# A change to a kernel

A Trainium2 kernel in raw Bass. Each change is traced through the code before it is run; then its result is given, and at the end why.

## The inputs

The reference program's inputs, by name, type and shape:

~~~text
L0_attn_x: float32 [2, 1024, 128]
L0_attn_ln_scale: float32 [128]
L0_attn_ln_bias: float32 [128]
L0_attn_wq: float32 [128, 128]
L0_attn_wk: float32 [128, 128]
L0_attn_wv: float32 [128, 128]
L0_ffn_gate_W: float32 [128, 8]
L0_ffn_W1: float32 [8, 128, 64]
L0_ffn_b1: float32 [8, 64]
L0_ffn_W2: float32 [8, 64, 128]
L0_ffn_b2: float32 [8, 128]
L0_ffn_Ws1: float32 [128, 64]
L0_ffn_bs1: float32 [64]
L0_ffn_Ws2: float32 [64, 128]
L0_ffn_bs2: float32 [128]
L0_ffn_route_scale: float32 []
L1_attn_Wq: float32 [128, 1024]
L1_attn_Wk: float32 [128, 512]
L1_attn_Wv: float32 [128, 512]
L1_attn_Wo: float32 [1024, 128]
L1_ffn_scale: float32 [128]
L1_ffn_gate_w: float32 [16, 128]
L1_ffn_gate_b: float32 [16]
L1_ffn_mlp1_w: float32 [16, 256, 128]
L1_ffn_mlp1_b: float32 [16, 256]
L1_ffn_mlp2_w: float32 [16, 128, 128]
L1_ffn_mlp2_b: float32 [16, 128]
~~~

## The kernel

This version passes the check below. Parts that the changes do not touch are left out, as marked.

~~~python
import math
from contextlib import ExitStack
import concourse.bass as bass
from concourse import mybir
F32 = mybir.dt.float32
BF16 = mybir.dt.bfloat16
F32R = mybir.dt.float32r
ALU = mybir.AluOpType
ACT = mybir.ActivationFunctionType
AX_X = mybir.AxisListType.X
P = 128
B, S, D = 2, 1024, 128
T = B * S
NT = T // P
TB = S // P
CH = 512
NCH = T // CH
H0, HD0 = 16, 8
# ... lines 19 to 22 left out
E0, K0, F0 = 8, 2, 64
E1, K1, F1 = 16, 4, 128
ALPHA, LIMIT = 1.702, 7.0
LOW, HIGH = -3.0e38, 3.0e38
SCALE0 = 1.0 / 128.0 ** 0.5
def wait_from(engine, sem, count):
    if not isinstance(count, int) or count > 0:
        engine.wait_ge(sem, count)
# ... lines 31 to 33 left out
    def __init__(self, engine, sem):
        self.engine, self.sem, self.n = engine, sem, 0
    def after(self, instruction):
        self.n += 1
        instruction.then_inc(self.sem, 1)
        self.engine.wait_ge(self.sem, self.n)
class Moments:
    def __init__(self, sb, name):
        self.raw = sb(f"{name}_raw", [P, NT, 6])
        self.both = sb(f"{name}_both", [P, NT, 2])
        self.of_root = sb(f"{name}_of_root", [P, NT])
        self.root = sb(f"{name}_root", [P, NT])
        self.inverse = sb(f"{name}_inverse", [P, NT])
        self.mean, self.variance = self.both[:, :, 0], self.both[:, :, 1]
def find_moments(dve, chain, src, moments):
    for tile in range(NT):
        last = dve.bn_stats(moments.raw[:, tile, :], src[:, tile, :])
    chain.after(last)
    for tile in range(NT):
        last = dve.bn_aggr(moments.both[:, tile, :], moments.raw[:, tile, :])
    chain.after(last)
def normalise(dve, chain, dst, src, moments, eps, root_asked, root_given, turn, ready=None):
# ... lines 56 to 60 left out
        last = dve.tensor_scalar(dst[:, tile, :], src[:, tile, :], moments.both[:, tile, 0:1], moments.inverse[:, tile:tile + 1],
                                 ALU.subtract, ALU.mult)
# ... lines 63 to 66 left out
def take_root(act, moments, root_asked, root_given, turn):
    act.wait_ge(root_asked, turn + 1)
    act.activation(moments.root[:, :], moments.of_root[:, :], ACT.Sqrt).then_inc(root_given, 1)
def transpose_tiles(pe, dst_bank, src, identity, chunk):
# ... lines 71 to 76 stand in the diff
UNITS0 = B * H0
TILES = TB
LEAD = 2 * TILES - 1
RING = 2
SCORES = 3
PROBS = 4
VALUE = HD0 + 1
# ... lines 84 to 99 left out
def ring_uses():
    yield from ring_before()
    for u in range(UNITS0):
# ... lines 103 to 109 stand in the diff
            return ctx.enter_context(nc.sbuf_tensor(name, shape, dt))
        def ps(name, shape):
# ... lines 112 to 118 stand in the diff
        first_inverse = sb("l0_first_inverse", [P, NT])
        w_qkv = sb("l0_w_qkv", [P, 3, D])
        affineT = sb("l0_affineT", [P, 2])
        parts = [sb("l0_q_parts", [P, 3, T], BF16), sb("l0_k_parts", [P, 3, T], BF16)]
        rest = sb("l0_rest", [P, 4, CH])
# ... lines 124 to 126 left out
        fold = sb("fold", [P, 2, VALUE])
        probs = sb("probs", [P, PROBS, 2, CH])
        heads = [sb(f"heads{i}", [P, CH]) for i in range(2)]
        inverse = sb("inverse", [P, 2, TB])
# ... lines 131 to 133 left out
        max_bank = [ps(f"max_bank{i}", [P, 2, CH]) for i in range(RING)]
        score_bank = [ps(f"score_bank{i}", [P, CH]) for i in range(SCORES)]
        summed = ps("summed", [P, CH])
        spare = score_bank + [summed]
# ... lines 138 to 140 left out
        w_in = sem("w_in")
        dve_step, root_asked, root_given = sem("dve_step"), sem("root_asked"), sem("root_given")
        normed_ready, tr_ready, tr_out = sem("normed_ready"), sem("tr_ready"), sem("tr_out")
        qk_ready, hi_ready, rest_ready = sem("qk_ready"), sem("hi_ready"), sem("rest_ready")
        mid_ready, lo_ready = sem("mid_ready"), sem("lo_ready")
        v_ready, v_out = sem("v_ready"), sem("v_out")
        first_out = sem("first_out")
        parts_out = [sem(f"parts_out{b}") for b in range(B)]
        rope_in, ones_set, residual_step = sem("rope_in"), sem("ones_set"), sem("residual_step")
        loaded = [sem(f"loaded{i}") for i in range(STACKS)]
        shift_in = [sem(f"shift_in{i}") for i in range(2)]
        staged, padded_set, fold_set = sem("staged"), sem("padded_set"), sem("fold_set")
# ... lines 153 to 161 stand in the diff
        def unit(i):
            b, which, half = i // NCH, i // CB % 2, i % CB
            c = b * CB + half
# ... lines 165 to 167 left out
        with nc.Block() as block:
            @block.sync
            def _(sp):
# ... lines 171 to 222 left out
                sp.wait_ge(first_out, 16 * 6)
                load_first()
                send_parts(0)
                sp.wait_ge(parts_out[0], 16 * 2)
                for x in range(2):
# ... lines 228 to 233 stand in the diff
                    for n in range(3) if u == 0 else (u + 2,):
                        pair, x = n // 2 + 2, n % 2
                        if pair < NPAIR:
                            if pair >= STACKS and x == 0:
                                sp.wait_ge(score_ready, (pair - STACKS + 1) * 2 * 2 * TB)
# ... lines 239 to 247 stand in the diff
                    for x in range(2):
                        pool.memset(stack[x * ROW + ROW // 2:(x + 1) * ROW, :], 1.0).then_inc(ones_set, 1)
# ... lines 250 to 258 left out
                for i in range(2 * NCH):
                    which, c, cols = unit(i)
                    pool.wait_ge(mid_ready, i + 1)
                    pool.tensor_tensor(parts[which][:, 2, cols], rest[:, i % 4, :], parts[which][:, 1, cols],
                                       ALU.subtract).then_inc(lo_ready, 1)
                def stage(pair):
                    if pair >= 2:
                        pool.wait_ge(used, (pair - 1) * 2 * GROUPS)
# ... lines 267 to 272 stand in the diff
                stage(1)
                scale, bias = (affine[:, i, :].unsqueeze(1).broadcast_to([P, NT, D]) for i in range(2))
                pool.tensor_tensor(normed[:, :, :], normed[:, :, :], scale, ALU.mult).then_inc(residual_step, 1)
                pool.wait_ge(residual_step, 1)
                pool.tensor_tensor(normed[:, :, :], normed[:, :, :], bias, ALU.add).then_inc(residual_step, 1)
                pool.wait_ge(residual_step, 2)
# ... lines 279 to 284 stand in the diff
                def find(b):
                    of = slice(b * TB, (b + 1) * TB)
# ... lines 287 to 330 left out
                def split(u, place):
# ... lines 332 to 337 left out
                    dve.scalar_tensor_tensor(out=shift[:, u % 2, 1, :], in0=mT, scalar=-1.0, in1=shift[:, u % 2, 0, :],
                                             op0=ALU.mult, op1=ALU.subtract).then_inc(freed, 1)
                def divide(u, place):
                    pair, half = divmod(u, 2)
                    dve.wait_ge(filled, place + 1)
                    tv = max_bank[place % RING][:, 0, 0:4 * 2 * VALUE].rearrange("p (c x w) -> p c x w", c=4, w=VALUE)
                    inv = inverse[:, u % 2, :].rearrange("p (c x) -> p c x", c=4)
                    dve.reciprocal(inv, tv[:, :, :, HD0]).then_inc(inverse_ready, 1)
# ... lines 346 to 351 stand in the diff
                        search(n, PLACE[use])
                    if what == "turn":
                        split(n, PLACE[use])
# ... lines 355 to 367 left out
                    take_rest(i)
# ... lines 369 to 374 stand in the diff
                def roots(b):
                    of = slice(b * TB, (b + 1) * TB)
                    for i in range(2):
                        act.wait_ge(root_asked, 2 * b + i + 1)
                        act.activation(moments.root[:, of], moments.of_root[:, of], ACT.Sqrt).then_inc(root_given, 1)
                def take_turned(c):
                    act.wait_ge(tr_ready, c + 1)
                    act.activation(normedT[:, c * CH:(c + 1) * CH], spare[c][:, :], ACT.Identity, scale=affineT[:, 0:1],
                                   bias=affineT[:, 1:2]).then_inc(tr_out, 1)
# ... lines 384 to 413 left out
                for step in range(UNITS0 * TB):
# ... lines 415 to 418 left out
                    for x in range(2):
                        e = 2 * step + x
                        act.wait_ge(score_ready, e + 1)
# ... lines 422 to 427 stand in the diff
                def turn_in(c):
                    pe.wait_ge(normed_ready, c + 1)
                    transpose_tiles(pe, spare[c], normed, t.identity[:, :], c).then_inc(tr_ready, 1)
                def project(i):
                    which, c, cols = unit(i)
                    pe.wait_ge(tr_out, c + 1 if i < 4 else max(c, i - 4) + 1)
# ... lines 434 to 489 left out
                def use(u, g):
# ... lines 491 to 495 left out
                    pe.wait_ge(prob_ready, 2 * (u * TB + 2 * g + 2))
                    for slot in range(4):
                        k, x = 2 * g + slot // 2, slot % 2
# ... lines 499 to 504 stand in the diff
                    def next_scores(count):
                        for _ in range(count):
# ... lines 507 to 523 left out
                    use(u, 0)
                    next_place()
# ... lines 526 to 536 stand in the diff
                pe.wait_ge(w_in, 16 * NW)
# ... lines 538 to 554 left out
def choose(dve, chain, padded, experts, chosen, top, wanted, marked):
    for tile in range(NT):
        last = dve.max(out=top[:, tile, :], in_=padded[:, tile, 0:experts])
    chain.after(last)
    chain.after(dve.tensor_copy(wanted[:, :, 0:chosen], top[:, :, 0:chosen]))
    for tile in range(NT):
        last = dve.match_replace(out=marked[:, tile, :], in_to_replace=wanted[:, tile, :],
                                 in_values=padded[:, tile, :], imm_value=HIGH)
    chain.after(last)
    chain.after(dve.tensor_scalar(marked[:, :, 0:experts], marked[:, :, 0:experts], HIGH, None, ALU.is_equal))
def split_weights(dve, chain, weight, parts, rest):
    chain.after(dve.tensor_copy(parts[:, :, 0, :], weight))
# ... lines 567 to 576 stand in the diff
            return ctx.enter_context(nc.sbuf_tensor(name, shape, dt))
        def ps(name, shape, dt=F32):
# ... lines 579 to 684 stand in the diff
                    chain.after(dve.tensor_copy(weightT[:, cols], part_bank[:, :]))
# ... lines 686 to 715 stand in the diff
                    if m < NP0:
# ... lines 717 to 760 stand in the diff
                    wait_from(pe, added, c)
# ... lines 762 to 799 stand in the diff
NB = len(BLOCKS)
# ... lines 801 to 811 left out
    yield "use", tile
# ... lines 813 to 854 left out
    ctx = ExitStack()
    with ctx:
        def sb(name, shape, dt=F32):
            return ctx.enter_context(nc.sbuf_tensor(name, shape, dt))
        def ps(name, shape):
            return ctx.enter_context(nc.psum_tensor(name, shape, F32))
        def sem(name):
            return ctx.enter_context(nc.semaphore(name))
        normed = sb("a1_normed", [P, NT, D])
        moments = Moments(sb, "a1_token")
        inT = [sb(f"a1_inT{i}", [P, T], F32R) for i in range(2)]
# ... lines 866 to 879 left out
        weight = sb("a1_weight", [P, 4, QB])
        inverse = sb("a1_inverse", [P, 4, QB])
        part = sb("a1_part", [P, 2, QB, D])
        mask16, identity16 = sb("a1_mask16", [P, P], BF16), sb("a1_identity16", [P, P], BF16)
        scores = [ps(f"a1_scores{i}", [P, S]) for i in range(2)]
        turn_bank = [ps(f"a1_turn{i}", [P, CH]) for i in range(2)]
        sum_bank, proj_bank = ps("a1_sum", [P, CH]), ps("a1_proj", [P, CH])
        first_banks = [proj_bank] + turn_bank + [sum_bank]
        DIRECT = 4
        dve_step, root_asked, root_given = sem("dve_step"), sem("root_asked"), sem("root_given")
        normed_ready, tr_ready, tr_out = sem("normed_ready"), sem("tr_ready"), sem("tr_out")
# ... lines 891 to 893 left out
        w_in, wo_in, cast_ready = sem("w_in"), sem("wo_in"), sem("cast_ready")
# ... lines 895 to 897 left out
        score_ready, lowest_ready, prob_ready = sem("score_ready"), sem("lowest_ready"), sem("prob_ready")
        turn_ready, used = sem("turn_ready"), sem("used")
        taken = [sem("taken_by_vector"), sem("taken_by_scalar")]
        heads_ready, out_ready, out_taken, added = sem("heads_ready"), sem("out_ready"), sem("out_taken"), sem("added")
# ... lines 902 to 982 left out
                def load(g):
                    sp.dma_start(w_whole[:, 0:GQ, :].rearrange("p q d -> p (q d)"), d["L1_attn_Wq"][:, bass.ds(g * (GQ * D1), GQ * D1)]).then_inc(w_in, 16)
                    sp.dma_start(w_whole[:, GQ, :], d["L1_attn_Wk"][:, bass.ds(g * D1, D1)]).then_inc(w_in, 16)
                    sp.dma_start(w_whole[:, GQ + 1, :], d["L1_attn_Wv"][:, bass.ds(g * D1, D1)]).then_inc(w_in, 16)
# ... lines 987 to 1200 left out
def layer1_mixture(nc, t, d, out):
    pad = E1 + 8 - K1
# ... lines 1203 to 1207 left out
    QT = CH // P
    OWN = 3
    HID, DOWN, GATED = 3, 3, 4
    ctx = ExitStack()
    with ctx:
        def sb(name, shape, dt=F32):
            return ctx.enter_context(nc.sbuf_tensor(name, shape, dt))
        def ps(name, shape, dt=F32):
            return ctx.enter_context(nc.psum_tensor(name, shape, dt))
        def sem(name):
            return ctx.enter_context(nc.semaphore(name))
        normed = sb("m1_normed", [P, NT, D])
        in_part = [sb(f"m1_inT{i}", [P, T], F32R) for i in range(2)]
        moments = Moments(sb, "m1_token")
# ... lines 1222 to 1224 left out
        gate_w, gate_b = sb("m1_gate_w", [P, E1]), sb("m1_gate_b", [P, E1])
        gate_part = [sb(f"m1_gate_part{i}", [P, E1], F32R) for i in range(2)]
        w1 = sb("m1_w1", [P, E1, F1])
        w1_part = [sb(f"m1_w1_part{i}", [P, E1, F1], F32R) for i in range(2)]
        w2 = sb("m1_w2", [P, E1, D])
        b1, b2 = sb("m1_b1", [P, E1]), sb("m1_b2", [E1, D])
        padded = sb("m1_padded", [P, NT, pad])
        marked = sb("m1_marked", [P, NT, pad])
        top, wanted = sb("m1_top", [P, NT, 8]), sb("m1_wanted", [P, NT, 8])
        weight, powers = sb("m1_weight", [P, NT, E1]), sb("m1_powers", [P, NT, E1])
        side = sb("m1_side", [P, NT, E1])
        total = sb("m1_total", [P, 2, NT])
        weightT = sb("m1_weightT", [E1, T])
        gated = sb("m1_gated", [P, GATED, CH])
        scaled = sb("m1_scaled", [P, 2, D])
        hid_bank = [ps(f"m1_hid{i}", [P, CH]) for i in range(HID)]
        down_bank = [ps(f"m1_down{i}", [P, QT, D]) for i in range(DOWN)]
        turn_bank = ps("m1_turn", [P, CH])
        gate_bank = ps("m1_gate", [P, NT, E1])
        w_in, dve_step, root_asked, root_given = sem("w_in"), sem("dve_step"), sem("root_asked"), sem("root_given")
        up_in = [sem(f"up_in{i}") for i in range(GROUPS)]
        down_in = [sem(f"down_in{i}") for i in range(GROUPS)]
        low_set, gate_split, w_split = sem("low_set"), sem("gate_split"), sem("w_split")
        normed_ready, tr_ready, tr_high, tr_low = sem("normed_ready"), sem("tr_ready"), sem("tr_high"), sem("tr_low")
        residual_ready, gate_ready = sem("residual_ready"), sem("gate_ready")
        exp_asked, exp_given, weight_ready = sem("exp_asked"), sem("exp_given"), sem("weight_ready")
        wT_ready, wT_out = sem("wT_ready"), sem("wT_out")
        hid_ready, glu_ready, clamped = sem("hid_ready"), sem("glu_ready"), sem("clamped")
        down_ready, summed, scaled_ready, added = sem("down_ready"), sem("summed"), sem("scaled_ready"), sem("added")
        stored = sem("stored")
        NW = 5
        ROUTED = [slice(0, QT), slice(QT, NT)]
# ... lines 1257 to 1267 left out
                def load(dst, src):
                    sp.dma_start(dst, src).then_inc(w_in, 16)
# ... lines 1270 to 1492 left out
                def turn_in(c):
                    pe.wait_ge(normed_ready, c + 1)
                    if c == 1:
                        pe.wait_ge(wT_out, 1)
                    if c >= 2:
                        pe.wait_ge(tr_low, c)
                    transpose_tiles(pe, turn_bank, normed, t.identity[:, :], c).then_inc(tr_ready, 1)
                def gate(r):
                    pe.wait_ge(tr_high, ROUTED[r].stop // QT)
                    pe.wait_ge(tr_low, ROUTED[r].stop // QT)
                    for tile in range(ROUTED[r].start, ROUTED[r].stop):
                        cols = slice(tile * P, (tile + 1) * P)
                        pe.matmul(gate_bank[:, tile, :], in_part[0][:, cols], gate_part[0][:, :], start=True, stop=False)
                        pe.matmul(gate_bank[:, tile, :], in_part[0][:, cols], gate_part[1][:, :], start=False, stop=False)
                        last = pe.matmul(gate_bank[:, tile, :], in_part[1][:, cols], gate_part[0][:, :], start=False, stop=True)
                    last.then_inc(gate_ready, 1)
# ... lines 1509 to 1566 left out
def two_layers(nc, d, out):
    t = Tensors()
    ctx = ExitStack()
    with ctx:
        def sb(name, shape, dt=F32):
            return ctx.enter_context(nc.sbuf_tensor(name, shape, dt))
        t.x = sb("x", [P, NT, D])
        t.identity = sb("identity", [P, P])
        t.mask32 = sb("mask32", [P, P])
        t.rope = sb("rope", [P, 4, S])
        t.parts_dram = [nc.dram_tensor(f"{name}_parts", (3, B * P, S), BF16, kind="Internal").ap() for name in ("q", "k")]
# ... lines 1578 to 1585 stand in the diff
    import numpy as np
    f32 = np.float32
    half = (np.arange(0, D1, 2, dtype=f32) / f32(D1)).astype(f32)
# ... lines 1589 to 1592 left out
    scale = f32(1.0) / np.sqrt(f32(D1))
    rope = np.stack([cos * scale, sin * scale, cos, sin]).astype(f32)
    spread0 = np.zeros((3, E0, E0 * F0 // P, P), f32)
# ... lines 1596 to 1626 left out
~~~

## The check

Each version is built for the chip and then run in the instruction-level simulator with its race detector on. The run must end, and the outputs must be finite and agree with the reference within bounds. A version can fail by a data race, a semaphore race, a deadlock, NaN or inf, wrong values, a read of memory that it has not written, or a refusal by the build. The simulator fills memory that was never written with NaN and refuses most reads of bytes that still belong to an earlier tile.

## Change 1, to the kernel above

~~~diff
--- before.py
+++ after.py
@@ -71,6 +71,103 @@
     for c in range(CH // P):
         last = pe.transpose(dst_bank[:, c * P:(c + 1) * P], src[:, chunk * (CH // P) + c, :], identity)
     return last
+class FirstMixture:
+    def __init__(self, nc, ctx):
+        def sb(name, shape, dt=F32):
+            return ctx.enter_context(nc.sbuf_tensor(name, shape, dt))
+        self.NP, self.NU, self.pad = E0 * F0 // P, E0 * F0 // P + 1, E0 + 8 - K0
+        self.inT = sb("m0_inT", [P, T])
+        self.moments = Moments(sb, "m0_token")
+        self.gate_w = sb("m0_gate_w", [P, E0])
+        self.route = sb("m0_route", [P, 1])
+        self.w1 = sb("m0_w1", [P, self.NP, 2, F0])
+        self.ws1 = sb("m0_ws1", [P, P])
+        self.w2 = sb("m0_w2", [P, self.NP, D])
+        self.ws2 = sb("m0_ws2", [P, D])
+        self.b1 = sb("m0_b1", [P, self.NU])
+        self.b2x3 = sb("m0_b2x3", [3 * E0, D])
+        self.bs2 = sb("m0_bs2", [P, 1])
+        self.spread32 = sb("m0_spread32", [3 * E0, self.NP, P])
+        self.spread = sb("m0_spread", [3 * E0, self.NP, P], BF16)
+        self.identity16 = sb("m0_identity16", [P, P], BF16)
+        self.padded = sb("m0_padded", [P, NT, self.pad])
+        self.marked = sb("m0_marked", [P, NT, self.pad])
+        self.top, self.wanted = sb("m0_top", [P, NT, 8]), sb("m0_wanted", [P, NT, 8])
+        self.weight = sb("m0_weight", [P, NT, E0])
+        self.rest = sb("m0_rest", [P, NT, E0])
+        self.total = sb("m0_total", [P, 2, NT])
+        self.parts = sb("m0_parts", [P, NT, 3, E0], BF16)
+    def loads(self, t, d):
+        yield self.gate_w[:, :], d["L0_ffn_gate_W"]
+        yield self.route[:, :], d["L0_ffn_route_scale"].partition_broadcast(P)
+        yield self.w1[:, :, :, :].rearrange("p m e f -> p (m e) f"), d["L0_ffn_W1"].rearrange("e d f -> d e f")
+        yield self.ws1[:, 0:F0], d["L0_ffn_Ws1"]
+        yield self.w2[:, :, :], d["L0_ffn_W2"].rearrange("(m e) f d -> (e f) m d", e=2)
+        yield self.ws2[0:F0, :], d["L0_ffn_Ws2"]
+        yield self.b1[:, 0:self.NP], d["L0_ffn_b1"]
+        yield self.b1[0:F0, self.NP:self.NU], d["L0_ffn_bs1"]
+        for i in range(3):
+            yield self.b2x3[i * E0:(i + 1) * E0, :], d["L0_ffn_b2"]
+        yield self.bs2[:, :], d["L0_ffn_bs2"]
+        yield self.spread32[:, :, :], d["spread0"]
+        yield t.mask32[:, :], d["mask"]
+    def find_moments(self, dve, chain, x, b):
+        tiles = range(b * TB, (b + 1) * TB)
+        for tile in tiles:
+            last = dve.bn_stats(self.moments.raw[:, tile, :], x[:, tile, :])
+        chain.after(last)
+        for tile in tiles:
+            last = dve.bn_aggr(self.moments.both[:, tile, :], self.moments.raw[:, tile, :])
+        chain.after(last)
+        of = slice(b * TB, (b + 1) * TB)
+        return dve.tensor_scalar(self.moments.of_root[:, of], self.moments.variance[:, of], 1e-5, None, ALU.add)
+    def give_root(self, act, b):
+        of = slice(b * TB, (b + 1) * TB)
+        return act.activation(self.moments.root[:, of], self.moments.of_root[:, of], ACT.Sqrt)
+    def normalise(self, dve, chain, normed, x, b):
+        of = slice(b * TB, (b + 1) * TB)
+        chain.after(dve.reciprocal(self.moments.inverse[:, of], self.moments.root[:, of]))
+        for tile in range(b * TB, (b + 1) * TB):
+            last = dve.tensor_scalar(normed[:, tile, :], x[:, tile, :], self.moments.both[:, tile, 0:1],
+                                     self.moments.inverse[:, tile:tile + 1], ALU.subtract, ALU.mult)
+            if tile % 4 == 3:
+                yield last
+    def gate(self, pe, gate_bank, b):
+        for tile in range(TB):
+            cols = slice((b * TB + tile) * P, (b * TB + tile + 1) * P)
+            last = pe.matmul(gate_bank[:, tile * E0:(tile + 1) * E0], self.inT[:, cols], self.gate_w[:, :], start=True, stop=True)
+        return last
+    def score(self, act, gate_bank, b):
+        of = slice(b * TB, (b + 1) * TB)
+        return act.activation(self.weight[:, of, :], gate_bank[:, 0:TB * E0].rearrange("p (t e) -> p t e", e=E0), ACT.Exp, scale=-1.0)
+    def rank(self, dve, chain, b):
+        of, tiles = slice(b * TB, (b + 1) * TB), range(b * TB, (b + 1) * TB)
+        w = self.weight[:, of, :]
+        chain.after(dve.tensor_scalar(w, w, 1.0, None, ALU.add))
+        chain.after(dve.reciprocal(w, w))
+        chain.after(dve.tensor_scalar(self.padded[:, of, 0:E0], w, self.route[:, 0:1], None, ALU.mult))
+        for tile in tiles:
+            last = dve.max(out=self.top[:, tile, :], in_=self.padded[:, tile, 0:E0])
+        chain.after(last)
+        chain.after(dve.tensor_copy(self.wanted[:, of, 0:K0], self.top[:, of, 0:K0]))
+    def mark(self, dve, chain, b):
+        of, tiles = slice(b * TB, (b + 1) * TB), range(b * TB, (b + 1) * TB)
+        for tile in tiles:
+            last = dve.match_replace(out=self.marked[:, tile, :], in_to_replace=self.wanted[:, tile, :],
+                                     in_values=self.padded[:, tile, :], imm_value=HIGH)
+        chain.after(last)
+        chain.after(dve.tensor_scalar(self.marked[:, of, 0:E0], self.marked[:, of, 0:E0], HIGH, None, ALU.is_equal))
+    def weigh(self, dve, chain, b):
+        of = slice(b * TB, (b + 1) * TB)
+        w, rest = self.weight[:, of, :], self.rest[:, of, :]
+        chain.after(dve.tensor_tensor(w, self.padded[:, of, 0:E0], self.marked[:, of, 0:E0], ALU.mult))
+        chain.after(dve.tensor_tensor(self.total[:, 0, of], self.top[:, of, 0], self.top[:, of, 1], ALU.add))
+        chain.after(dve.reciprocal(self.total[:, 1, of], self.total[:, 0, of]))
+        chain.after(dve.tensor_tensor(w, w, self.total[:, 1, of].unsqueeze(2).broadcast_to([P, TB, E0]), ALU.mult))
+        chain.after(dve.tensor_copy(self.parts[:, of, 0, :], w))
+        chain.after(dve.tensor_tensor(rest, w, self.parts[:, of, 0, :], ALU.subtract))
+        chain.after(dve.tensor_copy(self.parts[:, of, 1, :], rest))
+        return dve.tensor_tensor(self.parts[:, of, 2, :], rest, self.parts[:, of, 1, :], ALU.subtract)
 STACKS = 4
 ROW = 64
 VW = 32
@@ -103,7 +200,7 @@
         yield from filter(None, ring_of_unit(u))
     yield "fold", UNITS0 - 1
 PLACE = {use: i for i, use in enumerate(ring_uses())}
-def layer0(nc, t, d):
+def layer0(nc, t, d, m0):
     ctx = ExitStack()
     with ctx:
         def sb(name, shape, dt=F32):
@@ -112,7 +209,7 @@
             return ctx.enter_context(nc.psum_tensor(name, shape, F32))
         def sem(name):
             return ctx.enter_context(nc.semaphore(name))
-        normed = sb("l0_normed", [P, NT, D])
+        normed = t.normed0
         affine = sb("l0_affine", [P, 2, D])
         normedT = sb("l0_normedT", [P, T])
         moments = Moments(sb, "l0_token")
@@ -153,9 +250,13 @@
         filled, freed, joined, high_ready = sem("filled"), sem("freed"), sem("joined"), sem("high_ready")
         score_ready, prob_ready, used = sem("score_ready"), sem("prob_ready"), sem("used")
         heads_ready, inverse_ready = sem("heads_ready"), sem("inverse_ready")
+        mix_set, mix_in, mix_normed, mix_turned = sem("mix_set"), sem("mix_in"), sem("mix_normed"), sem("mix_turned")
+        mix_taken, mix_gate, mix_scored = sem("mix_taken"), sem("mix_gate"), sem("mix_scored")
+        mix_asked, mix_given = sem("mix_asked"), sem("mix_given")
         NW = 8
         CB = NCH // B
         GROUPS = TB // 2
+        SPARE = (PLACE["fold", UNITS0 - 2] + 1) % RING
         LOADS = [4] + [12] * (NPAIR - 1)
         def loads_by(pair):
             return 16 * sum(LOADS[p] for p in range(pair % STACKS, pair + 1, STACKS))
@@ -228,6 +329,8 @@
                     load_head(1, x)
                 send_parts(1)
                 subtract(0)
+                mixture_loads = list(m0.loads(t, d))
+                sp.wait_ge(mix_set, 5)
                 for u in range(UNITS0):
                     if u + 1 < UNITS0:
                         subtract(u + 1)
@@ -239,9 +342,14 @@
                             if pair == NPAIR // B and x == 0:
                                 sp.wait_ge(parts_out[1], 16 * 2)
                             load_head(pair, x)
-                    if u == 0:
-                        sp.dma_start(t.rope[:, :, :], d["rope"].rearrange("a p s -> p a s")).then_inc(rope_in, 16)
-                sp.wait_ge(rope_in, 16)
+                    if u in range(4, 12):
+                        table, half = divmod(u - 4, 2)
+                        sp.dma_start(t.rope[:, table, half * CH:(half + 1) * CH], d["rope"][table, :, half * CH:(half + 1) * CH]).then_inc(rope_in, 16)
+                    if u in range(12, 19):
+                        for dst, src in mixture_loads[2 * (u - 12):2 * (u - 12) + 2]:
+                            sp.dma_start(dst, src).then_inc(mix_in, 16)
+                sp.wait_ge(rope_in, 16 * 8)
+                sp.wait_ge(mix_in, 16 * len(mixture_loads))
             @block.gpsimd
             def _(pool):
                 for stack in k_stack:
@@ -267,6 +375,14 @@
                     width = 2 * TB * HD0
                     src = t.values0[:, pair * width:(pair + 1) * width].rearrange("p (x t w) -> p x t w", x=2, w=HD0)
                     pool.tensor_copy(v_tile[pair % 2][:, :, :, 0:HD0], src).then_inc(staged, 1)
+                pool.memset(m0.padded[:, :, E0:m0.pad], LOW).then_inc(mix_set, 1)
+                pool.memset(m0.wanted[:, :, K0:8], LOW).then_inc(mix_set, 1)
+                pool.memset(m0.ws1[:, F0:P], 0.0).then_inc(mix_set, 1)
+                pool.wait_ge(mix_set, 3)
+                pool.memset(m0.ws2[F0:P, :], 0.0).then_inc(mix_set, 1)
+                pool.wait_ge(mix_set, 4)
+                pool.memset(m0.b1[F0:P, m0.NP:m0.NU], 0.0).then_inc(mix_set, 1)
+                pool.wait_ge(mix_set, 5)
                 pool.wait_ge(padded_set, 4)
                 pool.wait_ge(v_out, NCH)
                 stage(0)
@@ -279,6 +395,9 @@
                 pool.tensor_tensor(t.x[:, :, :], t.x[:, :, :], normed[:, :, :], ALU.add).then_inc(residual_step, 1)
                 for pair in range(2, NPAIR):
                     stage(pair)
+                pool.wait_ge(mix_in, 16 * 14)
+                pool.tensor_copy(m0.spread[:, :, :], m0.spread32[:, :, :])
+                pool.tensor_copy(m0.identity16[:, :], t.identity[:, :])
             @block.vector
             def _(dve):
                 chain = Chain(dve, dve_step)
@@ -346,6 +465,23 @@
                     dve.wait_ge(inverse_ready, u + 1)
                     dst = t.attn0[:, pair * P:(pair + 1) * P].rearrange("p (x f c w) -> p f c x w", x=2, f=2, w=HD0)[:, half, :, :, :]
                     dve.tensor_tensor(dst, tv[:, :, :, 0:HD0], inv.unsqueeze(3).broadcast_to([P, 4, 2, HD0]), ALU.mult).then_inc(freed, 1)
+                def route_in():
+                    chain.after(add_heads(dve, t, 0, 0, H0))
+                    chain.after(add_heads(dve, t, 1, 0, H0 - 4))
+                    m0.find_moments(dve, chain, t.x, 0).then_inc(mix_asked, 1)
+                    dve.wait_ge(mix_given, 1)
+                    for last in m0.normalise(dve, chain, normed, t.x, 0):
+                        last.then_inc(mix_normed, 1)
+                    for c in range(CB):
+                        dve.wait_ge(mix_turned, c + 1)
+                        dve.tensor_copy(m0.inT[:, c * CH:(c + 1) * CH], max_bank[SPARE][:, c, :]).then_inc(mix_taken, 1)
+                def route():
+                    chain.after(add_heads(dve, t, 1, H0 - 4, H0 - 2))
+                    dve.wait_ge(mix_in, 16 * 14)
+                    dve.wait_ge(mix_scored, 1)
+                    m0.rank(dve, chain, 0)
+                    m0.mark(dve, chain, 0)
+                    chain.after(m0.weigh(dve, chain, 0))
                 def take_ring(use):
                     what, n = use
                     if what == "search":
@@ -369,6 +505,10 @@
                 for c in range(NCH):
                     take_values(c)
                 for use in ring_uses():
+                    if use == ("fold", UNITS0 - 2):
+                        route_in()
+                    if use == ("fold", UNITS0 - 1):
+                        route()
                     take_ring(use)
             @block.scalar
             def _(act):
@@ -422,6 +562,12 @@
                         act.activation(probs[:, step % PROBS, x, :], score_bank[e % SCORES][:, :], ACT.Exp, scale=SCALE0).then_inc(prob_ready, 1)
                     if k == 1 and u >= 1:
                         take(u - 1)
+                    if u == UNITS0 - 2 and k == TB - 1:
+                        act.wait_ge(mix_asked, 1)
+                        m0.give_root(act, 0).then_inc(mix_given, 1)
+                    if u == UNITS0 - 1 and k == 6:
+                        act.wait_ge(mix_gate, 1)
+                        m0.score(act, max_bank[SPARE][:, 0, :], 0).then_inc(mix_scored, 1)
                 take(UNITS0 - 1)
             @block.tensor
             def _(pe):
@@ -499,6 +645,15 @@
                         last = pe.matmul(summed[VW * slot:VW * (slot + 1), :], v_tile[pair % 2][:, x, k, :], probs[:, k % PROBS, x, :],
                                          start=(g == 0), stop=(g == GROUPS - 1), tile_position=(0, VW * slot))
                     last.then_inc(used, 1)
+                def turn_rows():
+                    pe.wait_ge(freed, PLACE["fold", UNITS0 - 2])
+                    for c in range(CB):
+                        pe.wait_ge(mix_normed, c + 1)
+                        transpose_tiles(pe, max_bank[SPARE][:, c, :], normed, t.identity[:, :], c).then_inc(mix_turned, 1)
+                def score_experts():
+                    pe.wait_ge(mix_in, 16 * 14)
+                    pe.wait_ge(mix_taken, CB)
+                    m0.gate(pe, max_bank[SPARE][:, 0, :], 0).then_inc(mix_gate, 1)
                 def unit_of(u):
                     scores = iter(range(2 * TB * u, 2 * TB * (u + 1)))
                     ring = ring_of_unit(u)
@@ -526,11 +681,15 @@
                     next_scores(3)
                     next_place()
                     use(u, 1)
+                    if u == UNITS0 - 1:
+                        turn_rows()
                     next_place()
                     next_scores(2)
                     next_place()
                     next_scores(1)
                     next_place()
+                    if u == UNITS0 - 1:
+                        score_experts()
                     next_scores(2)
                     next_place()
                     use(u, 2)
@@ -567,10 +726,13 @@
     chain.after(dve.tensor_tensor(rest[0], weight, parts[:, :, 0, :], ALU.subtract))
     chain.after(dve.tensor_copy(parts[:, :, 1, :], rest[0]))
     return dve.tensor_tensor(parts[:, :, 2, :], rest[0], parts[:, :, 1, :], ALU.subtract)
-def layer0_mixture(nc, t, d):
-    NP0 = E0 * F0 // P
-    NU = NP0 + 1
-    pad = E0 + 8 - K0
+def add_heads(dve, t, b, first, last):
+    of = slice(first * HD0, last * HD0)
+    half = t.x[:, b * TB:(b + 1) * TB, of].rearrange("p t (h w) -> p h t w", w=HD0)
+    src = t.attn0[:, b * S:(b + 1) * S].rearrange("p (h t w) -> p h t w", h=H0, w=HD0)[:, first:last, :, :]
+    return dve.tensor_tensor(half, half, src, ALU.add)
+def layer0_mixture(nc, t, m0):
+    NP0, NU = m0.NP, m0.NU
     ctx = ExitStack()
     with ctx:
         def sb(name, shape, dt=F32):
@@ -579,106 +741,29 @@
             return ctx.enter_context(nc.psum_tensor(name, shape, dt))
         def sem(name):
             return ctx.enter_context(nc.semaphore(name))
-        normed = sb("m0_normed", [P, NT, D])
-        inT = sb("m0_inT", [P, T])
-        moments = Moments(sb, "m0_token")
-        gate_w = sb("m0_gate_w", [P, E0])
-        route = sb("m0_route", [P, 1])
-        w1 = sb("m0_w1", [P, NP0, 2, F0])
-        ws1 = sb("m0_ws1", [P, P])
-        w2 = sb("m0_w2", [P, NP0, D])
-        ws2 = sb("m0_ws2", [P, D])
-        b1 = sb("m0_b1", [P, NU])
-        b2x3 = sb("m0_b2x3", [3 * E0, D])
-        bs2 = sb("m0_bs2", [P, 1])
-        spread32 = sb("m0_spread32", [3 * E0, NP0, P])
-        spread = sb("m0_spread", [3 * E0, NP0, P], BF16)
-        padded = sb("m0_padded", [P, NT, pad])
-        marked = sb("m0_marked", [P, NT, pad])
-        top, wanted = sb("m0_top", [P, NT, 8]), sb("m0_wanted", [P, NT, 8])
-        weight = sb("m0_weight", [P, NT, E0])
-        rest = sb("m0_rest", [P, NT, E0])
-        total = sb("m0_total", [P, 2, NT])
-        parts = sb("m0_parts", [P, NT, 3, E0], BF16)
         weightT = sb("m0_weightT", [3 * E0, T], BF16)
         weightT32 = sb("m0_weightT32", [3 * E0, T])
         hidden = sb("m0_hidden", [P, NU, CH])
         weighed = sb("m0_weighed", [P, NP0, CH])
         outT = sb("m0_outT", [P, CH])
-        identity16 = sb("m0_identity16", [P, P], BF16)
         hid_bank = [ps(f"m0_hid{i}", [P, CH]) for i in range(2)]
         wgt_bank = [ps(f"m0_wgt{i}", [P, CH]) for i in range(2)]
         sum_bank, turn_bank = ps("m0_sum", [P, CH]), ps("m0_turn", [P, NT // 4, D])
-        gate_bank = ps("m0_gate", [P, NT, E0])
+        spare = ps("m0_spare", [P, CH])
         part_bank = ps("m0_part", [3 * E0, CH], BF16)
-        w_in, dve_step, root_asked, root_given = sem("w_in"), sem("dve_step"), sem("root_asked"), sem("root_given")
-        low_set, normed_ready, tr_ready, tr_out = sem("low_set"), sem("normed_ready"), sem("tr_ready"), sem("tr_out")
-        gate_ready, prob_ready, cast_ready = sem("gate_ready"), sem("prob_ready"), sem("cast_ready")
+        dve_step, root_asked, root_given = sem("dve_step"), sem("root_asked"), sem("root_given")
+        normed_ready, tr_ready, tr_out = sem("normed_ready"), sem("tr_ready"), sem("tr_out")
+        gate_ready, prob_ready = sem("gate_ready"), sem("prob_ready")
         parts_ready, partT_ready, partT_out = sem("parts_ready"), sem("partT_ready"), sem("partT_out")
         hid_ready, act_ready, wgt_ready, weighed_ready = sem("hid_ready"), sem("act_ready"), sem("wgt_ready"), sem("weighed_ready")
         shared_used = sem("shared_used")
         sum_ready, out_ready, turn_ready, added = sem("sum_ready"), sem("out_ready"), sem("turn_ready"), sem("added")
-        NW = 14
+        FIRST = NCH // B
         ORDER = [NP0] + list(range(NP0))
-        def each_chunk(engine, body):
-            body(0)
-            with engine.Fori(1, NCH - 1) as c:
-                body(c)
-            body(NCH - 1)
-        def is_first(c):
-            return isinstance(c, int) and c == 0
-        def is_last(c):
-            return isinstance(c, int) and c == NCH - 1
         with nc.Block() as block:
-            @block.sync
-            def _(sp):
-                def load(dst, src):
-                    sp.dma_start(dst, src).then_inc(w_in, 16)
-                sp.wait_ge(low_set, 5)
-                load(gate_w[:, :], d["L0_ffn_gate_W"])
-                load(route[:, :], d["L0_ffn_route_scale"].partition_broadcast(P))
-                load(w1[:, :, :, :].rearrange("p m e f -> p (m e) f"), d["L0_ffn_W1"].rearrange("e d f -> d e f"))
-                load(ws1[:, 0:F0], d["L0_ffn_Ws1"])
-                load(w2[:, :, :], d["L0_ffn_W2"].rearrange("(m e) f d -> (e f) m d", e=2))
-                load(ws2[0:F0, :], d["L0_ffn_Ws2"])
-                load(b1[:, 0:NP0], d["L0_ffn_b1"])
-                load(b1[0:F0, NP0:NU], d["L0_ffn_bs1"])
-                for i in range(3):
-                    load(b2x3[i * E0:(i + 1) * E0, :], d["L0_ffn_b2"])
-                load(bs2[:, :], d["L0_ffn_bs2"])
-                load(spread32[:, :, :], d["spread0"])
-                load(t.mask32[:, :], d["mask"])
-            @block.gpsimd
-            def _(pool):
-                pool.memset(padded[:, :, E0:pad], LOW).then_inc(low_set, 1)
-                pool.memset(wanted[:, :, K0:8], LOW).then_inc(low_set, 1)
-                pool.memset(ws1[:, F0:P], 0.0).then_inc(low_set, 1)
-                pool.wait_ge(low_set, 3)
-                pool.memset(ws2[F0:P, :], 0.0).then_inc(low_set, 1)
-                pool.memset(b1[F0:P, NP0:NU], 0.0).then_inc(low_set, 1)
-                pool.wait_ge(w_in, 16 * NW)
-                pool.tensor_copy(spread[:, :, :], spread32[:, :, :]).then_inc(cast_ready, 1)
-                pool.tensor_copy(identity16[:, :], t.identity[:, :]).then_inc(cast_ready, 1)
             @block.vector
             def _(dve):
                 chain = Chain(dve, dve_step)
-                for b in range(B):
-                    half = t.x[:, b * TB:(b + 1) * TB, :].rearrange("p t (h w) -> p h t w", w=HD0)
-                    src = t.attn0[:, b * S:(b + 1) * S].rearrange("p (h t w) -> p h t w", h=H0, w=HD0)
-                    last = dve.tensor_tensor(half, half, src, ALU.add)
-                chain.after(last)
-                normalise(dve, chain, normed, t.x, moments, 1e-5, root_asked, root_given, 0, normed_ready)
-                dve.wait_ge(w_in, 16 * NW)
-                dve.wait_ge(low_set, 2)
-                dve.wait_ge(prob_ready, 1)
-                chain.after(dve.tensor_scalar(padded[:, :, 0:E0], weight[:, :, :], route[:, 0:1], None, ALU.mult))
-                choose(dve, chain, padded, E0, K0, top, wanted, marked)
-                chain.after(dve.tensor_tensor(weight[:, :, :], padded[:, :, 0:E0], marked[:, :, 0:E0], ALU.mult))
-                chain.after(dve.tensor_tensor(total[:, 0, :], top[:, :, 0], top[:, :, 1], ALU.add))
-                chain.after(dve.reciprocal(total[:, 1, :], total[:, 0, :]))
-                chain.after(dve.tensor_tensor(weight[:, :, :], weight[:, :, :],
-                                              total[:, 1, :].unsqueeze(2).broadcast_to([P, NT, E0]), ALU.mult))
-                split_weights(dve, chain, weight[:, :, :], parts, [rest[:, :, :]]).then_inc(parts_ready, 1)
                 def take_parts(c):
                     cols = slice(c * CH, (c + 1) * CH)
                     dve.wait_ge(partT_ready, c + 1)
@@ -686,30 +771,42 @@
                     dve.tensor_copy(weightT32[:, cols], weightT[:, cols]).then_inc(partT_out, 1)
                 def add(c):
                     dve.wait_ge(turn_ready, c + 1)
-                    xs = t.x[:, :, :].rearrange("p t d -> p (t d)")[:, bass.ds(c * CH, CH)]
-                    dve.tensor_tensor(xs, turn_bank[:, :, :].rearrange("p t d -> p (t d)"), xs, ALU.add).then_inc(added, 1)
+                    xs = t.x[:, 4 * c:4 * c + 4, :]
+                    dve.tensor_tensor(xs, turn_bank[:, :, :], xs, ALU.add).then_inc(added, 1)
+                def weigh_hidden(c, m):
+                    dve.wait_ge(act_ready, c * NU + (m + 2))
+                    dve.wait_ge(wgt_ready, c * NP0 + (m + 1))
+                    wait_from(dve, sum_ready, c)
+                    dve.tensor_tensor(weighed[:, m, :], hidden[:, m, :], wgt_bank[m % 2][:, :], ALU.mult).then_inc(weighed_ready, 1)
+                chain.after(add_heads(dve, t, 1, H0 - 2, H0))
+                m0.find_moments(dve, chain, t.x, 1).then_inc(root_asked, 1)
                 take_parts(0)
-                def body(c):
+                dve.wait_ge(root_given, 1)
+                for last in m0.normalise(dve, chain, t.normed0, t.x, 1):
+                    last.then_inc(normed_ready, 1)
+                for m in range(NP0):
+                    weigh_hidden(0, m)
+                    if m == 0:
+                        take_parts(1)
+                dve.wait_ge(prob_ready, 1)
+                m0.rank(dve, chain, 1)
+                weigh_hidden(1, 0)
+                m0.mark(dve, chain, 1)
+                weigh_hidden(1, 1)
+                m0.weigh(dve, chain, 1).then_inc(parts_ready, 1)
+                weigh_hidden(1, 2)
+                add(0)
+                take_parts(2)
+                weigh_hidden(1, 3)
+                take_parts(3)
+                for c in range(2, NCH):
                     for m in range(NP0):
-                        dve.wait_ge(act_ready, c * NU + (m + 2))
-                        dve.wait_ge(wgt_ready, c * NP0 + (m + 1))
-                        wait_from(dve, sum_ready, c)
-                        dve.tensor_tensor(weighed[:, m, :], hidden[:, m, :], wgt_bank[m % 2][:, :], ALU.mult).then_inc(weighed_ready, 1)
-                        if is_first(c) and m + 1 < NCH:
-                            take_parts(m + 1)
-                        if m == NP0 - 1 and not is_first(c):
+                        weigh_hidden(c, m)
+                        if m == NP0 - 1:
                             add(c - 1)
-                each_chunk(dve, body)
                 add(NCH - 1)
             @block.scalar
             def _(act):
-                take_root(act, moments, root_asked, root_given, 0)
-                for c in range(NCH):
-                    act.wait_ge(tr_ready, c + 1)
-                    act.activation(inT[:, c * CH:(c + 1) * CH], (hid_bank + wgt_bank)[c][:, :], ACT.Copy).then_inc(tr_out, 1)
-                act.wait_ge(gate_ready, 1)
-                act.activation(weight[:, :, :], gate_bank[:, :, :], ACT.Sigmoid).then_inc(prob_ready, 1)
-                act.wait_ge(w_in, 16 * NW)
                 def activate(c, j):
                     m = ORDER[j]
                     act.wait_ge(hid_ready, c * NU + (j + 1))
@@ -717,44 +814,45 @@
                         wait_from(act, weighed_ready, c * NP0 + (m + 1 - NP0))
                     else:
                         wait_from(act, shared_used, c)
-                    act.activation(hidden[:, m, :], hid_bank[j % 2][:, :], ACT.Gelu, bias=b1[:, m:m + 1]).then_inc(act_ready, 1)
+                    act.activation(hidden[:, m, :], hid_bank[j % 2][:, :], ACT.Gelu, bias=m0.b1[:, m:m + 1]).then_inc(act_ready, 1)
                 def leave(c):
                     act.wait_ge(sum_ready, c + 1)
                     wait_from(act, turn_ready, c)
-                    act.activation(outT[:, :], sum_bank[:, :], ACT.Identity, bias=bs2[:, 0:1]).then_inc(out_ready, 1)
+                    act.activation(outT[:, :], sum_bank[:, :], ACT.Identity, bias=m0.bs2[:, 0:1]).then_inc(out_ready, 1)
+                def take_turned(c):
+                    act.wait_ge(tr_ready, c - FIRST + 1)
+                    act.activation(m0.inT[:, c * CH:(c + 1) * CH], spare[:, :], ACT.Copy).then_inc(tr_out, 1)
+                act.wait_ge(root_asked, 1)
+                m0.give_root(act, 1).then_inc(root_given, 1)
                 for j in range(NU):
                     activate(0, j)
-                def body(c):
-                    if not is_first(c):
+                    if j == 2:
+                        take_turned(FIRST)
+                    if j == 3:
+                        take_turned(FIRST + 1)
+                act.wait_ge(gate_ready, 1)
+                m0.score(act, spare, 1).then_inc(prob_ready, 1)
+                for c in range(NCH):
+                    if c:
                         leave(c - 1)
-                    if not is_last(c):
+                    if c + 1 < NCH:
                         for j in range(NU):
                             activate(c + 1, j)
-                each_chunk(act, body)
                 leave(NCH - 1)
             @block.tensor
             def _(pe):
-                for c in range(NCH):
-                    pe.wait_ge(normed_ready, c + 1)
-                    transpose_tiles(pe, (hid_bank + wgt_bank)[c], normed, t.identity[:, :], c).then_inc(tr_ready, 1)
-                pe.wait_ge(w_in, 16 * NW)
-                for tile in range(NT):
-                    if tile % 4 == 0:
-                        pe.wait_ge(tr_out, tile // 4 + 1)
-                    last = pe.matmul(gate_bank[:, tile, :], inT[:, tile * P:(tile + 1) * P], gate_w[:, :], start=True, stop=True)
-                last.then_inc(gate_ready, 1)
                 def up(c, j):
                     m = ORDER[j]
                     wait_from(pe, act_ready, c * NU + (j - 1 if j else 0))
-                    w = w1[:, m, :, :].rearrange("p e f -> p (e f)") if m < NP0 else ws1[:, :]
-                    pe.matmul(hid_bank[j % 2][:, :], w, inT[:, bass.ds(c * CH, CH)], start=True, stop=True).then_inc(hid_ready, 1)
+                    w = m0.w1[:, m, :, :].rearrange("p e f -> p (e f)") if m < NP0 else m0.ws1[:, :]
+                    pe.matmul(hid_bank[j % 2][:, :], w, m0.inT[:, c * CH:(c + 1) * CH], start=True, stop=True).then_inc(hid_ready, 1)
                 def spread_weights(c, m):
-                    pe.matmul(wgt_bank[m % 2][:, :], spread[:, m, :], weightT[:, bass.ds(c * CH, CH)], start=True, stop=True).then_inc(wgt_ready, 1)
+                    pe.matmul(wgt_bank[m % 2][:, :], m0.spread[:, m, :], weightT[:, c * CH:(c + 1) * CH], start=True, stop=True).then_inc(wgt_ready, 1)
                 def turn_parts(c):
                     wait_from(pe, partT_out, c)
                     for k in range(4):
                         last = pe.transpose(part_bank[:, k * P:(k + 1) * P],
-                                            parts[:, 4 * c + k, :, :].rearrange("p a e -> p (a e)"), identity16[:, :])
+                                            m0.parts[:, 4 * c + k, :, :].rearrange("p a e -> p (a e)"), m0.identity16[:, :])
                     last.then_inc(partT_ready, 1)
                 def turn_sum(c):
                     pe.wait_ge(out_ready, c + 1)
@@ -762,38 +860,52 @@
                     for k in range(4):
                         last = pe.transpose(turn_bank[:, k, :], outT[:, k * P:(k + 1) * P], t.identity[:, :])
                     last.then_inc(turn_ready, 1)
-                for j in range(NU):
+                def turn_in(c):
+                    pe.wait_ge(normed_ready, c - FIRST + 1)
+                    wait_from(pe, tr_out, c - FIRST)
+                    transpose_tiles(pe, spare, t.normed0, t.identity[:, :], c).then_inc(tr_ready, 1)
+                turn_parts(0)
+                up(0, 0)
+                up(0, 1)
+                for j in range(2, NU):
                     up(0, j)
-                pe.wait_ge(cast_ready, 2)
-                pe.wait_ge(parts_ready, 1)
-                turn_parts(0)
-                def body(c):
-                    if isinstance(c, int):
-                        pe.wait_ge(partT_out, c + 1)
+                    if j == 3:
+                        turn_in(FIRST)
+                    if j == 4:
+                        turn_in(FIRST + 1)
+                for c in range(NCH):
+                    pe.wait_ge(partT_out, c + 1)
+                    if c == FIRST:
+                        pe.wait_ge(tr_out, B)
                     for m in range(2):
                         spread_weights(c, m)
-                    if not is_last(c):
+                    if c == 0:
+                        pe.wait_ge(tr_out, FIRST)
+                        m0.gate(pe, spare, 1).then_inc(gate_ready, 1)
+                    if c + 1 < NCH:
                         up(c + 1, 0)
                     wait_from(pe, out_ready, c)
                     pe.wait_ge(act_ready, c * NU + 1)
-                    pe.matmul(sum_bank[:, :], ws2[:, :], hidden[:, NP0, :], start=True, stop=False).then_inc(shared_used, 1)
-                    pe.matmul(sum_bank[:, :], b2x3[:, :], weightT32[:, bass.ds(c * CH, CH)], start=False, stop=False)
+                    pe.matmul(sum_bank[:, :], m0.ws2[:, :], hidden[:, NP0, :], start=True, stop=False).then_inc(shared_used, 1)
+                    pe.matmul(sum_bank[:, :], m0.b2x3[:, :], weightT32[:, c * CH:(c + 1) * CH], start=False, stop=False)
                     for m in range(NP0):
                         pe.wait_ge(weighed_ready, c * NP0 + (m + 1))
-                        last = pe.matmul(sum_bank[:, :], w2[:, m, :], weighed[:, m, :], start=False, stop=(m == NP0 - 1))
+                        last = pe.matmul(sum_bank[:, :], m0.w2[:, m, :], weighed[:, m, :], start=False, stop=(m == NP0 - 1))
                         if m == NP0 - 1:
                             last.then_inc(sum_ready, 1)
                         if m + 2 < NP0:
                             spread_weights(c, m + 2)
-                        if not is_last(c):
+                        if c + 1 < NCH:
                             up(c + 1, m + 1)
-                        if is_first(c) and m + 1 < NCH:
-                            turn_parts(m + 1)
-                        if m == 0 and not is_first(c):
+                        if c == 0 and m == 0:
+                            turn_parts(1)
+                        if c == 1 and m == 2:
+                            pe.wait_ge(parts_ready, 1)
+                            turn_parts(2)
+                        if c == 1 and m == 3:
+                            turn_parts(3)
+                        if m == 0 and c:
                             turn_sum(c - 1)
-                    if is_first(c):
-                        pe.wait_ge(partT_out, NCH)
-                each_chunk(pe, body)
                 turn_sum(NCH - 1)
 QB = 4
 BLOCKS = [(b, q, half) for b in range(B) for half in reversed(range(TB // QB)) for q in range(GQ)]
@@ -1578,8 +1690,10 @@
         with ExitStack() as first_layer:
           t.values0 = first_layer.enter_context(nc.sbuf_tensor("values0", [P, B * H0 * TB * HD0], F32))
           t.attn0 = first_layer.enter_context(nc.sbuf_tensor("attn0", [P, B * H0 * TB * HD0], F32))
-          layer0(nc, t, d)
-          layer0_mixture(nc, t, d)
+          t.normed0 = first_layer.enter_context(nc.sbuf_tensor("normed0", [P, NT, D], F32))
+          m0 = FirstMixture(nc, first_layer)
+          layer0(nc, t, d, m0)
+          layer0_mixture(nc, t, m0)
         layer1_attention(nc, t, d)
         layer1_mixture(nc, t, d, out)
 def shape_constants():
~~~

### Trace

1. Hunks in order.
   - `FirstMixture`: holds the m0 SBUF tensors and helpers that work on one batch half, 8 tiles each.
   - `layer0` takes `m0`; `normed` becomes `t.normed0`. Nine `mix_*` semaphores and `SPARE` are new.
   - sync: waits `mix_set` 5, splits rope into 8 loads and makes the mixture loads on `mix_in`.
   - gpsimd: five memsets, later copies into `spread` and `identity16`.
   - vector: `route_in` before fold 30, `route` before fold 31.
   - scalar: root at the end of unit 30, Exp in unit 31 at k=6.
   - tensor: `turn_rows` and `score_experts` in unit 31.
   - `layer0_mixture`: rewritten schedule; `gate_bank` becomes `spare`; the sync and gpsimd bodies are gone.
   - `two_layers`: allocates `normed0` and m0.

2. Loads. `loads` yields gate_w, route, w1, ws1, w2, ws2, two for b1, three for b2x3, bs2, spread32 and mask: 14. Units 12..18 issue two each, so 14. Every wait on `mix_in` is for 16*14, the full total, so no partial count is trusted. Rope: u=4..11 gives 4 tables by 2 halves, 8 loads, and the wait is 16*8.

3. Can `sp.wait_ge(mix_set, 5)` hang? The memsets come after the pool's `lo_ready` loop, and sync has already sent the parts by then. The pool gives all five before its `padded_set` and `v_out` waits, so nothing in sync's unit loop is needed for them. The memsets touch columns or partitions disjoint from the loads (`ws1[:, F0:P]` against `0:F0`; `ws2[F0:P]` against `0:F0`). The padding of `padded` and `wanted` reaches the vector engine through `mix_in`, since sync waited 5 before any of those loads.

4. Which heads does `route_in` read? A pair holds two heads and `half` picks four tiles, so unit u finishes half of pair u//2. Before fold 30, units 0..29 are folded: all of b=0, and b=1 heads 0..13. It adds b=1 only to head 12, so pairs through 13, units through 27. Is that same-engine read of `attn0` covered? Fold 29 waits `inverse_ready` on its own reciprocal, issued after folds 27 and 28 on a strictly FIFO engine. `route` adds heads 12 and 13 (units 28, 29), behind fold 30's corresponding wait. Heads 14, 15 follow after the block.

5. Does the pool's `t.x` + `normed` race with `route_in`? The pool issues that add before `stage(2)`. Its stage copies increment `staged`, and values of pairs from 2 on feed the sums that the vector engine divides. The PE's wait on `staged` is in omitted lines. An instruction completes only once all eight cores finish, and each core takes its shares in order, so a counted stage copy puts the add before it.

6. Bank use in unit 31. `SPARE` is the ring bank opposite fold 30's. `pe.wait_ge(freed, PLACE["fold", UNITS0 - 2])` means all earlier uses are freed, including the one that last held SPARE. The two transposed chunks go to `[:, 0, :]` and `[:, 1, :]`, each 512 fp32, a bank each, so copying chunk 0 while chunk 1 is turned collides with nothing. `score_experts` overwrites chunk 0's bank only after `mix_taken` 2.

7. Does fold 31 then overwrite SPARE under the scalar Exp read? Its matmuls need heads from `take(UNITS0 - 1)`, which the scalar engine issues after that Exp on its FIFO queue. The `heads_ready` wait itself is omitted, but fold data cannot exist otherwise. That `ring_of_unit(31)` holds no further use after fold 30 cannot be read.

8. Cycle test for layer 0.
   - Scalar at unit 30, k=7 waits `mix_asked`. The vector engine gives it after fold 29, whose heads come from `take(29)` at unit 30, k=1.
   - Scalar gives `mix_given`; the vector engine gives `mix_normed` 1, 2; PE turns after `use(31, 1)`, which needs probabilities of k up to 3.
   - The vector engine gives `mix_taken` 2, PE gates, scalar at k=6 passes.
   - PE scores before the gate need banks freed at most three scores back, exp 10 of the unit (counted from 0) at the latest, which is k=5 and precedes the wait.
   - `route` waits `mix_scored` before fold 31, but fold 30 is already taken. No cycle.

9. Routing arithmetic: Exp(-x), add 1, reciprocal is the former sigmoid. `max` sees 8 elements; `match_replace` sees 14, all written. Each dependent step is chained.

10. `spread` and `identity16` are copied without an increment. Their readers are in the next `nc.Block`. The old add of `t.x` after the pool's residual write shows no other printed wait across that block boundary either; the builder's boundary is not printed, so some doubt stays.

11. Space. New m0 residency in layer 0 is about 22 KiB per partition (inT 8, w1, w2 and spread32 2 each, the rest small); `normed` is only moved. The full total cannot be formed. Mixture PSUM is hid 2, wgt 2, sum, turn, spare, part: 8 banks at most.

12. Mixture start. PE: `turn_parts(0)`, up(0,0..3) with `act_ready` 1 and 2, `turn_in(2)` on `normed_ready` 1, up(0,4) on 3, `turn_in(3)` on `normed_ready` 2 and `tr_out` 1. Scalar takes chunk 2 after j=2 and chunk 3 after j=3, so `act_ready` 3 precedes its first wait. Vector takes parts 0 before normalising; that needs only the first PE instructions. Then PE waits `partT_out` 1, spreads, waits `tr_out` 2 and gates into `spare`, which both copies have left.

13. Trip c=0: `weigh_hidden(0, 0)` gives weighed 1; PE turns parts 1 after `partT_out` 1; vector takes them and continues. up(1,2) needs `act_ready` 6; scalar runs the unit-1 activations before `leave(0)`, so it is reached.

14. Trip c=1: PE waits `partT_out` 2 and out 1. Vector ranks, gives weighed 5, marks, 6, weighs and gives `parts_ready`, then 7. PE at m=2 consumes 7 and turns parts 2 with `partT_out` 2. Vector's `add(0)` needs `turn_ready` 1, made at m=0. It takes parts 2, then weighed 8; PE at m=3 turns parts 3 on `partT_out` 3. No circle.

15. Trips c=2 and 3: waits `partT_out` 3 and 4 are met; chunks 2 and 3 of inT were covered by `tr_out` 2. `turn_sum(c - 1)` needs `added` c-1: add(0) is done before c=2's, add(1) before c=3's. `add(3)` ends.

16. Removed waits: `low_set`, `cast_ready` and `w_in` are replaced by `mix_set`, `mix_in` and the block boundary. No fault is found. The riskiest new access is fold 31's reuse of SPARE, closed by the scalar order Exp then `take(UNITS0 - 1)`. The forecast is a pass, with remaining doubt in the omitted ring and allocation lines.

Verdict before the run: it passes the check (chance of passing: 82 in 100).

### Result

The version passed the check. It also gave the right result on a Trainium2 chip.

## Why change 1 passed

A near version failed with a data race:

~~~text
RaceCondition: Serialization hazard (Pool instruction with Q7 core 0 writing SBUF partitions 64-79 then Pool instruction with Q7 core 4 writing SBUF partitions 64-79): the earlier instruction is Pool instruction #31 and engine Pool is only synchronized with Pool instructions through #30 when the current instruction issues; two Q7 cores both reading, or both writing, the same 16 SBUF partitions at the same time can corrupt data and hang the Pool engine (seen on trn2 hardware). Make the Pool engine wait for the earlier instruction's completion before it issues the current one.
Earlier instruction:
[cut]
~~~

From that version to this one:

~~~diff
--- before.py
+++ after.py
@@ -383,4 +383,5 @@
                 pool.wait_ge(mix_set, 4)
                 pool.memset(m0.b1[F0:P, m0.NP:m0.NU], 0.0).then_inc(mix_set, 1)
+                pool.wait_ge(mix_set, 5)
                 pool.wait_ge(padded_set, 4)
                 pool.wait_ge(v_out, NCH)
~~~

The easiest place to break is the run of Pool memsets. `pool.memset(m0.b1[F0:P, m0.NP:m0.NU], 0.0)` starts at partition 64, so, counted from the operand's start, Q7 core 0 writes partitions 64-79. An operand starting at partition 0 gives those partitions to core 4. The added `pool.wait_ge(mix_set, 5)` makes Pool wait for this fifth memset before it issues anything more.

The near version lacks only that line. Its message names an earlier write by core 0 on 64-79, instruction #31, with Pool synchronized through #30. That fits: `pool.wait_ge(mix_set, 4)` covers the `ws2` memset, likely #30, and leaves the `b1` memset, likely #31. The later instruction is likely the first copy of `stage(0)` into `v_tile`, whose shape is not printed. The waits on `padded_set` and `v_out` concern other work and do not cover #31.

The bytes of the two writes need not overlap; the rule, from the message, is about two cores both reading, or both writing, the same 16 partitions. The Trainium skill's GPSIMD page adds that consecutive Pool instructions are no barrier between the cores. Likewise `pool.wait_ge(mix_set, 3)` orders the `ws1` memset (start 0) before the `ws2` memset (start 64). The near version on a chip: not run.

The trace in hindsight. The forecast was right, though no step tested the place where the near version broke. Step 3 came closest: it counted the five increments and found bytes "disjoint from the loads", which is true, but it did not ask which Q7 core writes which partitions when the start moves between 0 and 64. Step 16 named fold 31's reuse of SPARE as the riskiest access; the near run points to the `b1` memset instead.

The recount gives 14 loads, 8 rope loads, a pad of 14, 22,652 bytes per partition for m0 and 8 PSUM banks.

Steps 5, 6, 7 and 8 rest partly on left-out waits and ring lines. The pass settles for this version the doubts over allocation, the ring and the block boundary.

To carry over. When a change adds Pool instructions whose operands start at different partitions, map each one's Q7 cores from its own start and check for a completion wait wherever two cores meet on the same 16 partitions, even if the bytes differ.
